# A change to a kernel

A Trainium2 kernel in Tile. Each change is traced through the code before it is run; then its result is given, and at the end why.

## The kernel

This version passes the check below.

~~~python
from contextlib import ExitStack
import concourse.bass as bass
import concourse.tile as tile
from concourse import mybir
from concourse.masks import make_identity
from concourse._compat import with_exitstack
F32 = mybir.dt.float32
U8 = mybir.dt.uint8
AF = mybir.ActivationFunctionType
ALU = mybir.AluOpType
AX = mybir.AxisListType
PSUM = bass.MemoryType.PSUM
P = 128
EPS = 1e-5
MASKED = 3.0e38
FLOOR = -1.0e38
TINY = 1.0e-30
@with_exitstack
def xattn_ffn_kernel(
    ctx: ExitStack,
    tc: tile.TileContext,
    x: bass.AP,
    ctxT: bass.AP,
    mask: bass.AP,
    pbias: bass.AP,
    lnw: bass.AP,
    wqT: bass.AP,
    wkT: bass.AP,
    wvT: bass.AP,
    woT: bass.AP,
    wgT: bass.AP,
    wuT: bass.AP,
    wdT: bass.AP,
    ag: bass.AP,
    au: bass.AP,
    ad: bass.AP,
    out: bass.AP,
):
    nc = tc.nc
    B, S, D = x.shape
    H = pbias.shape[0]
    INTER = wgT.shape[1]
    T = B * S
    DC = D // P
    GH = 4
    NG = H // GH
    GW = GH * P
    TH = T // 512
    NI = (INTER + P - 1) // P
    assert S == P and D == 512 and T == 1024
    HC = DC // 2
    HW = GW // 2
    ADD, SUB = ALU.add, ALU.subtract
    def pools(stack):
        def pool(name, bufs=1, **kw):
            return stack.enter_context(tc.tile_pool(name=name, bufs=bufs, **kw))
        return pool
    pool = pools(ctx)
    const = pool("const")
    dram = pool("dram", space=bass.MemoryType.DRAM)
    attn = ExitStack()
    pool = pools(attn)
    wpool = pool("wpool", 4)
    spool = pool("spool", 2)
    toks = pool("toks")
    acts = pool("acts", 19)
    work = pool("work", 2, side="right")
    small = pool("small", 4, side="right")
    ps = pool("psA", 2, space=PSUM)
    def load_w(name, src, eng=None):
        t = wpool.tile([P, DC, GW], F32, tag="w", name=name)
        (eng or nc.sync).dma_start(t, src.rearrange("(c p) n -> p c n", p=P))
        return t
    def load_kv(g):
        cols = bass.ts(g, GW)
        wk = load_w(f"wk{g}", wkT[:, cols], nc.scalar if g == 0 else None)
        return wk, load_w(f"wv{g}", wvT[:, cols])
    def load_q(g):
        return load_w(f"wq{g}", wqT[:, bass.ts(g, GW)])
    ctx_sb = toks.tile([P, DC + 3, T], F32, tag="ctx", name="ctx_sb")
    for cs in (slice(HC, DC), slice(0, HC)):
        for th in range(TH):
            nc.sync.dma_start(
                ctx_sb[:, cs, bass.ts(th, 512)],
                ctxT[cs.start * P : cs.stop * P, bass.ts(th, 512)].rearrange(
                    "(c p) t -> p c t", p=P
                ),
            )
    x_in = [acts.tile([P, 2, D], F32, tag="a", name=f"x_{i}") for i in range(B // 2)]
    parked = [dram.tile([P, D], F32, name=f"parked_{b}") for b in range(B)]
    for b in range(B):
        nc.gpsimd.dma_start(x_in[b // 2][:, b % 2, :], x[b])
    kv_w = {0: load_kv(0)}
    q_w = {0: load_q(0)}
    lnw_sb = const.tile([P, DC], F32, name="lnw_sb")
    nc.sync.dma_start(lnw_sb, lnw.rearrange("(c p) -> p c", p=P))
    mask_u8 = const.tile([P, B, S], U8, name="mask_u8")
    nc.sync.dma_start(mask_u8, mask.rearrange("b q k -> q b k"))
    ident = const.tile([P, P], F32, name="ident")
    make_identity(nc, ident)
    mneg = const.tile([P, B, S], F32, name="mneg")
    nc.vector.tensor_scalar(mneg, mask_u8, 1.0, MASKED, ALU.subtract, ALU.mult)
    ag_sb = const.tile([P, NI], F32, name="ag_sb")
    au_sb = const.tile([P, NI], F32, name="au_sb")
    ad_sb = const.tile([P, D], F32, name="ad_sb")
    def rstd_of(dst, src, scale):
        nc.vector.tensor_scalar(dst, src, scale, EPS, ALU.mult, ALU.add)
        nc.scalar.activation(dst, dst, AF.Sqrt)
        nc.vector.reciprocal(dst, dst)
    def moments(mv, b, st, src):
        nc.vector.bn_stats(st, src)
        nc.vector.bn_aggr(mv[:, b, :], st)
    def transposed(y, b, dst, scale, tp):
        for c in range(DC):
            nc.tensor.transpose(tp[:, c, :], y[:, bass.ts(c, P)], ident)
        cols = dst[:, :DC, bass.ts(b, S)]
        if scale is None:
            nc.vector.tensor_copy(cols, tp)
        else:
            nc.vector.tensor_tensor(
                cols, tp, scale.unsqueeze(2).to_broadcast([P, DC, P]), ALU.mult
            )
    hT = toks.tile([P, DC + 3, T], F32, tag="hT", name="hT")
    mv1 = const.tile([P, B, 2], F32, name="mv1")
    def norm1(b):
        st = small.tile([P, nc.vector.BN_STATS_DIM], F32, tag="st", name=f"st_{b}")
        xb = x_in[b // 2][:, b % 2, :]
        moments(mv1, b, st, xb)
        rs = small.tile([P, 1], F32, tag="rs", name=f"rs_{b}")
        rstd_of(rs, mv1[:, b, 1:2], 1.0)
        y = work.tile([P, D], F32, tag="s", name=f"y_{b}", bufs=4)
        nc.vector.tensor_scalar(
            y, xb, mv1[:, b, 0:1], rs, ALU.subtract, ALU.mult
        )
        nc.gpsimd.tensor_tensor(xb, xb, y, ALU.add)
        nc.gpsimd.dma_start(parked[b], xb)
        sq = work.tile([P, D], F32, tag="aT", name=f"sq_{b}")
        ss = small.tile([P, 1], F32, tag="ss", name=f"ss_{b}")
        nc.scalar.activation(sq, y, AF.Square, accum_out=ss)
        rr = small.tile([P, 1], F32, tag="rr", name=f"rr_{b}")
        rstd_of(rr, ss, 1.0 / D)
        hn = work.tile([P, D], F32, tag="pT", name=f"hn_{b}")
        nc.vector.tensor_scalar_mul(hn, y, rr)
        transposed(hn, b, hT, lnw_sb, ps.tile([P, DC, P], F32, tag="pt", name="tp"))
    def sums_a(eng, a11, a12, a21, a22, s1, s2, s4):
        eng.tensor_tensor(s1, a21, a22, ADD)
        eng.tensor_tensor(s2, s1, a11, SUB)
        eng.tensor_tensor(a21, a11, a21, SUB)
        eng.tensor_tensor(s4, a12, s2, SUB)
        return {1: a11, 2: a12, 3: s4, 4: a22, 5: s1, 6: s2, 7: a21}
    def sums_b(eng, b11, b12, b21, b22, t1, t2, t4):
        eng.tensor_tensor(t1, b12, b11, SUB)
        eng.tensor_tensor(t2, b22, t1, SUB)
        eng.tensor_tensor(b12, b22, b12, SUB)
        eng.tensor_tensor(t4, b21, t2, SUB)
        return {1: b11, 2: b21, 3: b22, 4: t4, 5: t1, 6: t2, 7: b12}
    def combine_rows(name, w):
        a11, a12 = w[:, :HC, :HW], w[:, HC:, :HW]
        a21, a22 = w[:, :HC, HW:], w[:, HC:, HW:]
        s = spool.tile([P, 3, HC, HW], F32, tag="S", name=f"S_{name}")
        s1, s2, s4 = s[:, 0], s[:, 1], s[:, 2]
        return sums_a(nc.gpsimd, a11, a12, a21, a22, s1, s2, s4)
    def combine_tokens(src):
        b11, b12 = src[:, :HC, :512], src[:, :HC, 512:]
        b21, b22 = src[:, HC:DC, :512], src[:, HC:DC, 512:]
        t1, t2, t4 = (
            src[:, DC + i, :].rearrange("p (c n) -> p c n", c=HC) for i in range(3)
        )
        return sums_b(nc.vector, b11, b12, b21, b22, t1, t2, t4)
    def seven(name, tiles, product, part):
        def bank(i):
            return [
                ps.tile([P, 512], F32, tag="mm", name=f"mm_{name}_{i}_{t}") for t in tiles
            ]
        m = bank(2)
        for t in tiles:
            product(2, t, m[t], True)
            nc.scalar.copy(part(1, 1, t), m[t])
            yield
        m = bank(1)
        for t in tiles:
            product(1, t, m[t], True)
            nc.vector.tensor_tensor(part(1, 1, t), part(1, 1, t), m[t], ADD)
            yield
        for i, r, c in ((6, 1, 2), (7, 2, 2), (4, 2, 1)):
            for t in tiles:
                product(i, t, m[t], False)
                nc.scalar.copy(part(r, c, t), m[t])
                yield
        m = bank(5)
        for i, r, c in ((5, 2, 2), (3, 1, 2)):
            for t in tiles:
                product(i, t, m[t], i == 5)
                nc.vector.tensor_tensor(part(r, c, t), part(r, c, t), m[t], ADD)
                yield
    def project_T(name, w, src, heads):
        for j in range(GH):
            heads.append(acts.tile([P, T], F32, tag="a", name=f"{name}_{j}"))
        def product(i, t, out, first):
            for c in range(HC):
                nc.tensor.matmul(
                    out, w[i][:, c, bass.ts(t, P)], src[i][:, c, :],
                    start=(first and c == 0), stop=(c == HC - 1), skip_group_check=True,
                )
        def part(r, c, t):
            return heads[2 * (r - 1) + t][:, bass.ts(c - 1, 512)]
        yield from seven(name, range(2), product, part)
    def project_V(name, w, src, pairs):
        for i in range(B // 2):
            pairs.append(acts.tile([P, 2, GW], F32, tag="a", name=f"{name}_{i}"))
        def product(i, t, out, first):
            for k in range(2):
                for c in range(HC):
                    nc.tensor.matmul(
                        out[:, bass.ts(k, HW)],
                        src[i][:, c, bass.ts(2 * t + k, S)], w[i][:, c, :],
                        start=(first and k == 0 and c == 0), stop=(c == HC - 1),
                        skip_group_check=True,
                    )
        def part(r, c, t):
            return pairs[2 * (c - 1) + t][:, :, bass.ts(r - 1, HW)]
        yield from seven(name, range(2), product, part)
    def probabilities(g, b, qT, kT, pb):
        cols = bass.ts(b, S)
        n = f"{g}_{b}"
        s = work.tile([P, GH, S], F32, tag="s", name=f"s_{n}", bufs=4)
        nc.gpsimd.tensor_tensor(
            s, pb, mneg[:, b : b + 1, :].to_broadcast([P, GH, S]), ALU.add
        )
        sc = ps.tile([P, GH, S], F32, tag="sc", name=f"sc_{n}")
        for j in range(GH):
            nc.tensor.matmul(
                sc[:, j, :], qT[:, j, bass.ts(b % 2, S)], kT[j][:, cols], start=True, stop=True
            )
        nc.vector.tensor_tensor(s, sc, s, ALU.add)
        mx = small.tile([P, GH], F32, tag="mx", name=f"mx_{n}")
        nc.vector.tensor_reduce(mx, s, AX.X, ALU.max)
        nmx = small.tile([P, GH], F32, tag="nmx", name=f"nmx_{n}")
        nc.vector.tensor_scalar(nmx, mx, FLOOR, -1.0, ALU.max, ALU.mult)
        sm = small.tile([P, GH], F32, tag="sm", name=f"sm_{n}")
        for j in range(GH):
            nc.scalar.activation(
                s[:, j, :], s[:, j, :], AF.Exp,
                bias=nmx[:, j : j + 1], accum_out=sm[:, j : j + 1],
            )
        ri = small.tile([P, GH], F32, tag="ri", name=f"ri_{n}")
        nc.vector.tensor_scalar_max(ri, sm, TINY)
        nc.vector.reciprocal(ri, ri)
        nc.vector.tensor_tensor(
            s, s, ri.unsqueeze(2).to_broadcast([P, GH, S]), ALU.mult
        )
        return s
    def transpose_p(g, b, p):
        n = f"{g}_{b}"
        pt = ps.tile([P, GH, S], F32, tag="pt", name=f"pt_{n}")
        for j in range(GH):
            nc.tensor.transpose(pt[:, j, :], p[:, j, :], ident)
        pT = work.tile([P, GH, S], F32, tag="pT", name=f"pT_{n}")
        nc.scalar.copy(pT, pt)
        return pT
    att = [
        [dram.tile([P, 2, GH, S], F32, name=f"att_{g}_{i}") for i in range(B // 2)]
        for g in range(NG)
    ]
    def attend(g, b, pT, v):
        n = f"{g}_{b}"
        av = ps.tile([P, GH, S], F32, tag="av", name=f"av_{n}")
        for j in range(GH):
            nc.tensor.matmul(
                av[:, j, :], v[b // 2][:, b % 2, bass.ts(j, P)], pT[:, j, :],
                start=True, stop=True,
            )
        aT = work.tile([P, GH, S], F32, tag="aT", name=f"aT_{n}")
        nc.vector.tensor_copy(aT, av)
        nc.sync.dma_start(att[g][b // 2][:, b % 2], aT)
    pend = []
    def advance(lag):
        while len(pend) > lag:
            g, b, p, v = pend.pop(0)
            attend(g, b, transpose_p(g, b, p), v)
    def kv(g, out):
        wk, wv = kv_w.pop(g)
        kT, v = [], []
        out[g] = kT, v
        yield from project_T(f"k{g}", combine_rows(f"k{g}", wk), ctx_t, kT)
        yield from project_V(f"v{g}", combine_rows(f"v{g}", wv), ctx_t, v)
    queries = [dram.tile([P, GH, T], F32, name=f"queries_{g}") for g in range(NG)]
    ctx_t = combine_tokens(ctx_sb)
    kvs = {}
    for n, _ in enumerate(kv(0, kvs)):
        if n % 2 == 1 and n < 2 * B:
            norm1(n // 2)
    h_t = combine_tokens(hT)
    nf = INTER // P
    for t, src in ((ag_sb, ag), (au_sb, au)):
        nc.sync.dma_start(t[:, :nf], src[: nf * P].rearrange("(c p) -> p c", p=P))
        if INTER % P:
            nc.sync.dma_start(t[: INTER % P, nf : nf + 1], src[nf * P :].unsqueeze(1))
    nc.sync.dma_start(ad_sb, ad.partition_broadcast(P))
    for g in range(NG):
        if g + 1 < NG:
            q_w[g + 1] = load_q(g + 1)
        else:
            kv_w[1] = load_kv(1)
        heads = []
        for _ in project_T(f"q{g}", combine_rows(f"q{g}", q_w.pop(g)), h_t, heads):
            pass
        for j in range(GH):
            nc.sync.dma_start(queries[g][:, j, :], heads[j])
    def load_bias(g):
        pb = work.tile([P, GH, S], F32, tag="pb", name=f"pb{g}")
        nc.sync.dma_start(pb, pbias[g * GH : (g + 1) * GH].rearrange("h q k -> q h k"))
        return pb
    def load_queries(g, i):
        q = acts.tile([P, GH, 2 * S], F32, tag="a", name=f"q_{g}_{i}")
        nc.sync.dma_start(q, queries[g][:, :, bass.ts(i, 2 * S)])
        return q
    todo = [(g, i) for g in range(NG) for i in range(B // 2)]
    biases, ahead = {0: load_bias(0)}, {}
    for n in todo[:2]:
        ahead[n] = load_queries(*n)
    for g in range(NG):
        kT, v = kvs.pop(g)
        pb = biases.pop(g)
        if g + 1 < NG:
            biases[g + 1] = load_bias(g + 1)
        if g + 2 < NG:
            kv_w[g + 2] = load_kv(g + 2)
        products = kv(g + 1, kvs) if g + 1 < NG else iter(())
        for b in range(B):
            if b % 2 == 0:
                qT = ahead.pop((g, b // 2))
                at = todo.index((g, b // 2)) + 2
                if at < len(todo):
                    ahead[todo[at]] = load_queries(*todo[at])
            pend.append((g, b, probabilities(g, b, qT, kT, pb), v))
            advance(2)
            for _ in range(4 if b % 2 else 3):
                next(products, None)
    advance(0)
    attn.close()
    outp, ffn = ExitStack(), ExitStack()
    pool = pools(outp)
    wos = pool("wos", NG, reuse_waits="tile")
    ats = pool("ats", 5, reuse_waits="tile")
    keep = pools(ffn)("keep", side="right", reuse_waits="tile")
    work = pool("work3", 2, side="right", reuse_waits="tile")
    ps = pool("psO", 7, space=PSUM, reuse_waits="tile")
    h2T = keep.tile([P, DC, T], F32, name="h2T")
    x1 = keep.tile([P, B, D], F32, name="x1")
    for b in range(B):
        nc.sync.dma_start(x1[:, b, :], parked[b])
    mv2 = const.tile([P, B, 2], F32, name="mv2")
    rs2 = const.tile([P, B], F32, name="rs2")
    wo_t = []
    for g in range(NG):
        w = wos.tile([P, GH, D], F32, tag="w", name=f"wo{g}")
        nc.sync.dma_start(w, woT[bass.ts(g, GW), :].rearrange("(c p) n -> p c n", p=P))
        t = wos.tile([P, 3, HC, HW], F32, tag="T", name=f"T_o{g}")
        wo_t.append(sums_b(
            nc.gpsimd, w[:, :HC, :HW], w[:, :HC, HW:], w[:, HC:, :HW], w[:, HC:, HW:],
            t[:, 0], t[:, 1], t[:, 2],
        ))
    def attended(g, i):
        a = ats.tile([P, 2, GH, S], F32, tag="a", name=f"a_{g}_{i}")
        nc.sync.dma_start(a, att[g][i])
        s = ats.tile([P, 3, HC, S], F32, tag="S", name=f"S_a{g}_{i}")
        return sums_a(
            nc.vector, a[:, 0, :HC], a[:, 0, HC:], a[:, 1, :HC], a[:, 1, HC:],
            s[:, 0], s[:, 1], s[:, 2],
        )
    for i in range(B // 2):
        banks = [ps.tile([P, 2, HW], F32, tag="m", name=f"m{k}_{i}") for k in range(4)]
        m = {n: banks[k // 2][:, k % 2, :] for k, n in enumerate((1, 2, 6, 7, 4, 5, 3))}
        for g in range(NG):
            sa = attended(g, i)
            for k, n in enumerate((1, 2, 6, 7, 4, 5, 3)):
                for c in range(HC):
                    nc.tensor.matmul(
                        m[n], sa[n][:, c, :], wo_t[g][n][:, c, :],
                        start=(g == 0 and c == 0 and k % 2 == 0),
                        stop=(g == NG - 1 and c == HC - 1), skip_group_check=True,
                    )
        r1, r2 = x1[:, 2 * i, :], x1[:, 2 * i + 1, :]
        u = work.tile([P, 3, HW], F32, tag="u", name=f"u_{i}")
        nc.scalar.copy(u[:, 0], m[1])
        nc.vector.tensor_tensor(u[:, 1], u[:, 0], m[6], ADD)
        nc.vector.tensor_tensor(u[:, 2], u[:, 1], m[7], ADD)
        nc.vector.tensor_tensor(r1[:, :HW], r1[:, :HW], m[2], ADD)
        nc.gpsimd.tensor_tensor(r1[:, :HW], r1[:, :HW], u[:, 0], ADD)
        nc.vector.tensor_tensor(r1[:, HW:], r1[:, HW:], m[5], ADD)
        nc.vector.tensor_tensor(r1[:, HW:], r1[:, HW:], m[3], ADD)
        nc.gpsimd.tensor_tensor(r1[:, HW:], r1[:, HW:], u[:, 1], ADD)
        nc.vector.tensor_tensor(r2, r2, banks[2][:].rearrange("p a n -> p (a n)"), ADD)
        nc.vector.tensor_tensor(
            r2.rearrange("p (a n) -> p a n", a=2), r2.rearrange("p (a n) -> p a n", a=2),
            u[:, 2:3].to_broadcast([P, 2, HW]), ADD,
        )
        for b in (2 * i, 2 * i + 1):
            st = work.tile([P, nc.vector.BN_STATS_DIM], F32, tag="st", name=f"st2_{b}")
            moments(mv2, b, st, x1[:, b, :])
        pair = slice(2 * i, 2 * i + 2)
        rstd_of(rs2[:, pair], mv2[:, pair, 1], 1.0)
        for b in (2 * i, 2 * i + 1):
            y = work.tile([P, D], F32, tag="y", name=f"y2_{b}")
            nc.vector.tensor_scalar(
                y, x1[:, b, :], mv2[:, b, 0:1], rs2[:, b : b + 1], ALU.subtract, ALU.mult
            )
            transposed(
                y, b, h2T, None, ps.tile([P, DC, P], F32, tag="tp", name="tp2", bufs=1)
            )
    outp.close()
    pool = pools(ffn)
    fw = pool("fw", reuse_waits="tile")
    acts = pool("act", NI, reuse_waits="tile")
    work = pool("work4", 2, side="right", reuse_waits="tile")
    ps = pool("psF", 2, space=PSUM, reuse_waits="tile")
    NB = (INTER + GW - 1) // GW
    def load_gate_up(i):
        c0, n = i * GW, min(GW, INTER - i * GW)
        tiles = []
        for nm, src in (("wg", wgT), ("wu", wuT)):
            t = fw.tile([P, DC, GW], F32, tag="w", name=f"{nm}_{i}", bufs=4)
            nc.sync.dma_start(
                t[:, :, :n], src[:, c0 : c0 + n].rearrange("(c p) n -> p c n", p=P)
            )
            tiles.append(t)
        return tiles
    def load_down():
        t = fw.tile([P, NI, D], F32, tag="wd", name="wd")
        full = INTER // P
        nc.sync.dma_start(t[:, :full, :], wdT[: full * P, :].rearrange("(c p) n -> p c n", p=P))
        if INTER % P:
            nc.sync.dma_start(t[: INTER % P, full, :], wdT[full * P :, :])
        return t
    gate_up = [load_gate_up(0)]
    wd = load_down()
    act = []
    for ic in range(NI):
        m = min(P, INTER - ic * P)
        if ic % GH == 0 and ic // GH + 1 < NB:
            gate_up.append(load_gate_up(ic // GH + 1))
        wg, wu = gate_up[ic // GH]
        wc = slice((ic % GH) * P, (ic % GH) * P + m)
        act.append(acts.tile([P, T], F32, tag="a", name=f"act_{ic}"))
        for th in range(TH):
            cols = bass.ts(th, 512)
            gp = ps.tile([P, 512], F32, tag="mm", name=f"gp_{th}_{ic}")
            for c in range(DC):
                nc.tensor.matmul(
                    gp[:m], wg[:, c, wc], h2T[:, c, cols], start=(c == 0), stop=(c == DC - 1)
                )
            up = ps.tile([P, 512], F32, tag="up", name=f"up_{th}_{ic}")
            for c in range(DC):
                nc.tensor.matmul(
                    up[:m], wu[:, c, wc], h2T[:, c, cols], start=(c == 0), stop=(c == DC - 1)
                )
            sg = work.tile([P, 512], F32, tag="pT", name=f"sg_{th}_{ic}")
            nc.scalar.activation(sg[:m], gp[:m], AF.Sigmoid, scale=ag_sb[:m, ic : ic + 1])
            nc.vector.scalar_tensor_tensor(
                sg[:m], gp[:m], ag_sb[:m, ic : ic + 1], sg[:m], ALU.mult, ALU.mult
            )
            nc.vector.scalar_tensor_tensor(
                act[ic][:m, cols], up[:m], au_sb[:m, ic : ic + 1], sg[:m], ALU.mult, ALU.mult
            )
    for b in range(B):
        o = ps.tile([P, D], F32, tag="o", name=f"dn_{b}")
        for ic in range(NI):
            m = min(P, INTER - ic * P)
            nc.tensor.matmul(
                o, act[ic][:m, bass.ts(b, S)], wd[:m, ic, :],
                start=(ic == 0), stop=(ic == NI - 1),
            )
        r = work.tile([P, D], F32, tag="aT", name=f"r_{b}")
        nc.vector.tensor_tensor(r, o, ad_sb, ALU.mult)
        nc.vector.tensor_tensor(r, r, x1[:, b, :], ALU.add)
        nc.sync.dma_start(out[b], r)
    ffn.close()
_OUT = ((8, 128, 512), 'float32')
def kernel(**inputs):
    import numpy as _np
    import concourse.bacc as _bacc
    import concourse.tile as _tile
    from concourse import mybir as _mybir
    from concourse.bass_utils import run_bass_kernel_spmd as _run
    a = {k: _np.asarray(v) for k, v in inputs.items()}
    c = a["ctx_4096"]
    laid = {
        "x": a["x"],
        "ctxT": c.reshape(-1, c.shape[-1]).T,
        "mask": a["mask_BxSxS2_bk0"],
        "pbias": a["L0_xattn_position_bias"],
        "lnw": a["L0_xattn_ln_weight"],
        "wqT": a["L0_xattn_w_q"].T,
        "wkT": a["L0_xattn_w_k"].T,
        "wvT": a["L0_xattn_w_v"].T,
        "woT": a["L0_xattn_w_out"].T,
        "wgT": a["L0_ffn_Wg"].T,
        "wuT": a["L0_ffn_Wu"].T,
        "wdT": a["L0_ffn_Wd"].T,
        "ag": a["L0_ffn_ag"],
        "au": a["L0_ffn_au"],
        "ad": a["L0_ffn_ad"],
    }
    nc = _bacc.Bacc("TRN2", target_bir_lowering=False, num_devices=1)
    arrays, args = {}, []
    for name, v in laid.items():
        v = _np.ascontiguousarray(v)
        arrays[f"in_{name}_dram"] = v
        args.append(nc.dram_tensor(f"in_{name}_dram", v.shape, _mybir.dt.from_np(v.dtype), kind="ExternalInput").ap())
    args.append(nc.dram_tensor("out_0_dram", _OUT[0], _mybir.dt.from_np(_np.dtype(_OUT[1])), kind="ExternalOutput").ap())
    with _tile.TileContext(nc) as tc:
        xattn_ffn_kernel(tc, *args)
    r = _run(nc, [arrays], core_ids=[0])
    return r.results[0]["out_0_dram"]
~~~

## The check

Each version is built for the chip and then run in the instruction-level simulator with its race detector on. The run must end, and the outputs must be finite and agree with the reference within bounds. A version can fail by a data race, a semaphore race, a deadlock, NaN or inf, wrong values, a read of memory that it has not written, or a refusal by the build. The simulator fills memory that was never written with NaN and refuses most reads of bytes that still belong to an earlier tile. Tile gives a tile its slot at its first write; tiles of one tag take their slots in the order in which the code first writes them, while other ready work may be reordered; a deadlock over slots is found when the kernel is built. The race detector takes semaphore waits and drains, with what follows from them, as order. Queue order serves between TensorE's matmuls and transposes, except in the row-tile case below; on another engine it does not order a compute instruction's write after an earlier compute instruction's read, whatever the distance. It also counts as data races, when nothing orders them, two engines on one PSUM bank and 32-partition quadrant, reads included; two matmuls from different row tiles of one tiling mode into one bank and quadrant; and two Pool instructions in which different Q7 cores both read or both write the same 16 partitions, the cores being counted from each operand's start partition. A wait on an engine's compute instruction covers its earlier compute instructions. Most reads of SBUF or PSUM bytes last written under another tensor's name are refused, padding included.

## Change 1, to the kernel above

~~~diff
--- before.py
+++ after.py
@@ -1,3 +1,4 @@
+import itertools
 from contextlib import ExitStack
 import concourse.bass as bass
 import concourse.tile as tile
@@ -58,39 +59,47 @@
     pool = pools(ctx)
     const = pool("const")
     dram = pool("dram", space=bass.MemoryType.DRAM)
-    attn = ExitStack()
-    pool = pools(attn)
-    wpool = pool("wpool", 4)
-    spool = pool("spool", 2)
-    toks = pool("toks")
-    acts = pool("acts", 19)
-    work = pool("work", 2, side="right")
-    small = pool("small", 4, side="right")
-    ps = pool("psA", 2, space=PSUM)
-    def load_w(name, src, eng=None):
+    acts = pool("acts", 19, reuse_waits="tile")
+    work = pool("work", 2, side="right", reuse_waits="tile")
+    small = pool("small", 4, side="right", reuse_waits="tile")
+    proj, rows, attn = ExitStack(), ExitStack(), ExitStack()
+    toks = pools(proj)("toks", reuse_waits="tile")
+    spool = pools(proj)("spool", 2, reuse_waits="tile")
+    wpool = pools(proj)("wpool", 4, reuse_waits="tile")
+    hpool = pools(rows)("hpool", side="right", reuse_waits="tile")
+    ps = pools(attn)("psA", 2, space=PSUM)
+    def load_w(name, src):
         t = wpool.tile([P, DC, GW], F32, tag="w", name=name)
-        (eng or nc.sync).dma_start(t, src.rearrange("(c p) n -> p c n", p=P))
+        nc.sync.dma_start(t, src.rearrange("(c p) n -> p c n", p=P))
         return t
     def load_kv(g):
         cols = bass.ts(g, GW)
-        wk = load_w(f"wk{g}", wkT[:, cols], nc.scalar if g == 0 else None)
-        return wk, load_w(f"wv{g}", wvT[:, cols])
+        return load_w(f"wk{g}", wkT[:, cols]), load_w(f"wv{g}", wvT[:, cols])
     def load_q(g):
         return load_w(f"wq{g}", wqT[:, bass.ts(g, GW)])
     ctx_sb = toks.tile([P, DC + 3, T], F32, tag="ctx", name="ctx_sb")
-    for cs in (slice(HC, DC), slice(0, HC)):
-        for th in range(TH):
-            nc.sync.dma_start(
-                ctx_sb[:, cs, bass.ts(th, 512)],
-                ctxT[cs.start * P : cs.stop * P, bass.ts(th, 512)].rearrange(
-                    "(c p) t -> p c t", p=P
-                ),
-            )
+    wk0 = wpool.tile([P, DC, GW], F32, tag="w", name="wk0")
+    wv0 = wpool.tile([P, DC, GW], F32, tag="w", name="wv0")
+    def load_part(eng, t, src, fh, cols):
+        eng.dma_start(
+            t[:, bass.ts(fh, HC), cols],
+            src[bass.ts(fh, D // 2), cols].rearrange("(c p) n -> p c n", p=P),
+        )
+    lo, hi, both = slice(0, HW), slice(HW, GW), slice(0, GW)
+    for fh in (1, 0):
+        load_part(nc.scalar, wk0, wkT, fh, lo)
+        load_part(nc.sync, ctx_sb, ctxT, fh, slice(0, 512))
+    for fh in (1, 0):
+        load_part(nc.scalar, wv0, wvT, fh, lo)
+        load_part(nc.sync, ctx_sb, ctxT, fh, slice(512, T))
+        load_part(nc.scalar, wk0, wkT, fh, hi)
+    for fh in (1, 0):
+        load_part(nc.scalar, wv0, wvT, fh, hi)
+    kv_w = {0: (wk0, wv0)}
     x_in = [acts.tile([P, 2, D], F32, tag="a", name=f"x_{i}") for i in range(B // 2)]
     parked = [dram.tile([P, D], F32, name=f"parked_{b}") for b in range(B)]
     for b in range(B):
-        nc.gpsimd.dma_start(x_in[b // 2][:, b % 2, :], x[b])
-    kv_w = {0: load_kv(0)}
+        nc.sync.dma_start(x_in[b // 2][:, b % 2, :], x[b])
     q_w = {0: load_q(0)}
     lnw_sb = const.tile([P, DC], F32, name="lnw_sb")
     nc.sync.dma_start(lnw_sb, lnw.rearrange("(c p) -> p c", p=P))
@@ -110,17 +119,16 @@
     def moments(mv, b, st, src):
         nc.vector.bn_stats(st, src)
         nc.vector.bn_aggr(mv[:, b, :], st)
-    def transposed(y, b, dst, scale, tp):
+    def transposed(y, cols, scale, tp):
         for c in range(DC):
             nc.tensor.transpose(tp[:, c, :], y[:, bass.ts(c, P)], ident)
-        cols = dst[:, :DC, bass.ts(b, S)]
         if scale is None:
             nc.vector.tensor_copy(cols, tp)
         else:
             nc.vector.tensor_tensor(
                 cols, tp, scale.unsqueeze(2).to_broadcast([P, DC, P]), ALU.mult
             )
-    hT = toks.tile([P, DC + 3, T], F32, tag="hT", name="hT")
+    hT = hpool.tile([P, DC + 3, T], F32, tag="hT", name="hT")
     mv1 = const.tile([P, B, 2], F32, name="mv1")
     def norm1(b):
         st = small.tile([P, nc.vector.BN_STATS_DIM], F32, tag="st", name=f"st_{b}")
@@ -140,18 +148,20 @@
         rr = small.tile([P, 1], F32, tag="rr", name=f"rr_{b}")
         rstd_of(rr, ss, 1.0 / D)
         hn = work.tile([P, D], F32, tag="pT", name=f"hn_{b}")
-        nc.vector.tensor_scalar_mul(hn, y, rr)
-        transposed(hn, b, hT, lnw_sb, ps.tile([P, DC, P], F32, tag="pt", name="tp"))
+        nc.scalar.activation(hn, y, AF.Copy, scale=rr)
+        transposed(
+            hn, hT[:, :DC, bass.ts(b, S)], lnw_sb, ps.tile([P, DC, P], F32, tag="pt", name="tp")
+        )
     def sums_a(eng, a11, a12, a21, a22, s1, s2, s4):
         eng.tensor_tensor(s1, a21, a22, ADD)
         eng.tensor_tensor(s2, s1, a11, SUB)
         eng.tensor_tensor(a21, a11, a21, SUB)
         eng.tensor_tensor(s4, a12, s2, SUB)
         return {1: a11, 2: a12, 3: s4, 4: a22, 5: s1, 6: s2, 7: a21}
-    def sums_b(eng, b11, b12, b21, b22, t1, t2, t4):
+    def sums_b(eng, b11, b12, b21, b22, t1, t2, t4, eng3=None):
         eng.tensor_tensor(t1, b12, b11, SUB)
         eng.tensor_tensor(t2, b22, t1, SUB)
-        eng.tensor_tensor(b12, b22, b12, SUB)
+        (eng3 or eng).tensor_tensor(b12, b22, b12, SUB)
         eng.tensor_tensor(t4, b21, t2, SUB)
         return {1: b11, 2: b21, 3: b22, 4: t4, 5: t1, 6: t2, 7: b12}
     def combine_rows(name, w):
@@ -166,11 +176,11 @@
         t1, t2, t4 = (
             src[:, DC + i, :].rearrange("p (c n) -> p c n", c=HC) for i in range(3)
         )
-        return sums_b(nc.vector, b11, b12, b21, b22, t1, t2, t4)
-    def seven(name, tiles, product, part):
+        return sums_b(nc.vector, b11, b12, b21, b22, t1, t2, t4, nc.gpsimd)
+    def seven(name, tiles, product, part, tag):
         def bank(i):
             return [
-                ps.tile([P, 512], F32, tag="mm", name=f"mm_{name}_{i}_{t}") for t in tiles
+                ps.tile([P, 512], F32, tag=tag, name=f"mm_{name}_{i}_{t}") for t in tiles
             ]
         m = bank(2)
         for t in tiles:
@@ -204,8 +214,8 @@
                 )
         def part(r, c, t):
             return heads[2 * (r - 1) + t][:, bass.ts(c - 1, 512)]
-        yield from seven(name, range(2), product, part)
-    def project_V(name, w, src, pairs):
+        yield from seven(name, range(2), product, part, "mm")
+    def project_V(name, w, src, pairs, tag="mm"):
         for i in range(B // 2):
             pairs.append(acts.tile([P, 2, GW], F32, tag="a", name=f"{name}_{i}"))
         def product(i, t, out, first):
@@ -219,7 +229,7 @@
                     )
         def part(r, c, t):
             return pairs[2 * (c - 1) + t][:, :, bass.ts(r - 1, HW)]
-        yield from seven(name, range(2), product, part)
+        yield from seven(name, range(2), product, part, tag)
     def probabilities(g, b, qT, kT, pb):
         cols = bass.ts(b, S)
         n = f"{g}_{b}"
@@ -282,14 +292,22 @@
         wk, wv = kv_w.pop(g)
         kT, v = [], []
         out[g] = kT, v
-        yield from project_T(f"k{g}", combine_rows(f"k{g}", wk), ctx_t, kT)
-        yield from project_V(f"v{g}", combine_rows(f"v{g}", wv), ctx_t, v)
+        keys = project_T(f"k{g}", combine_rows(f"k{g}", wk), ctx_t, kT)
+        if g:
+            yield from keys
+            yield from project_V(f"v{g}", combine_rows(f"v{g}", wv), ctx_t, v)
+        else:
+            yield from itertools.islice(keys, 4)
+            values = project_V(f"v{g}", combine_rows(f"v{g}", wv), ctx_t, v, "sc")
+            yield from itertools.islice(values, 4)
+            yield from keys
+            yield from values
     queries = [dram.tile([P, GH, T], F32, name=f"queries_{g}") for g in range(NG)]
     ctx_t = combine_tokens(ctx_sb)
     kvs = {}
     for n, _ in enumerate(kv(0, kvs)):
-        if n % 2 == 1 and n < 2 * B:
-            norm1(n // 2)
+        if n % 2 == 1 and 5 <= n < 5 + 2 * B:
+            norm1((n - 5) // 2)
     h_t = combine_tokens(hT)
     nf = INTER // P
     for t, src in ((ag_sb, ag), (au_sb, au)):
@@ -307,6 +325,29 @@
             pass
         for j in range(GH):
             nc.sync.dma_start(queries[g][:, j, :], heads[j])
+    rows.close()
+    outp = ExitStack()
+    wos = pools(outp)("wosA", 2, side="right", reuse_waits="tile")
+    wo_t = {}
+    def load_wo(g):
+        src = woT[bass.ts(g, GW), :].rearrange("(c p) n -> p c n", p=P)
+        if g == NG - 1:
+            up, dn, t12, t4 = (
+                acts.tile([P, 2, D], F32, tag="a", name=f"wo{g}_{k}") for k in range(4)
+            )
+            nc.sync.dma_start(up, src[:, :HC])
+            nc.sync.dma_start(dn, src[:, HC:])
+            t1, t2, t4 = (
+                t.rearrange("p (c n) -> p c n", c=HC) for t in (t12[:, 0], t12[:, 1], t4[:, 0])
+            )
+        else:
+            w = wos.tile([P, GH, D], F32, tag="w", name=f"wo{g}")
+            nc.sync.dma_start(w, src)
+            t = wos.tile([P, 3, HC, HW], F32, tag="T", name=f"T_o{g}")
+            up, dn, t1, t2, t4 = w[:, :HC], w[:, HC:], t[:, 0], t[:, 1], t[:, 2]
+        wo_t[g] = sums_b(
+            nc.gpsimd, up[:, :, :HW], up[:, :, HW:], dn[:, :, :HW], dn[:, :, HW:], t1, t2, t4
+        )
     def load_bias(g):
         pb = work.tile([P, GH, S], F32, tag="pb", name=f"pb{g}")
         nc.sync.dma_start(pb, pbias[g * GH : (g + 1) * GH].rearrange("h q k -> q h k"))
@@ -327,65 +368,56 @@
         if g + 2 < NG:
             kv_w[g + 2] = load_kv(g + 2)
         products = kv(g + 1, kvs) if g + 1 < NG else iter(())
+        if g in (1, 2):
+            load_wo(g - 1)
+        if g == NG - 1:
+            proj.close()
+            wos = pools(outp)("wosB", NG - 3, reuse_waits="tile")
         for b in range(B):
             if b % 2 == 0:
                 qT = ahead.pop((g, b // 2))
                 at = todo.index((g, b // 2)) + 2
                 if at < len(todo):
                     ahead[todo[at]] = load_queries(*todo[at])
+            if g == NG - 1 and b < NG - 2:
+                load_wo(b + 2)
             pend.append((g, b, probabilities(g, b, qT, kT, pb), v))
             advance(2)
             for _ in range(4 if b % 2 else 3):
                 next(products, None)
     advance(0)
     attn.close()
-    outp, ffn = ExitStack(), ExitStack()
-    pool = pools(outp)
-    wos = pool("wos", NG, reuse_waits="tile")
-    ats = pool("ats", 5, reuse_waits="tile")
-    keep = pools(ffn)("keep", side="right", reuse_waits="tile")
-    work = pool("work3", 2, side="right", reuse_waits="tile")
     ps = pool("psO", 7, space=PSUM, reuse_waits="tile")
-    h2T = keep.tile([P, DC, T], F32, name="h2T")
-    x1 = keep.tile([P, B, D], F32, name="x1")
-    for b in range(B):
-        nc.sync.dma_start(x1[:, b, :], parked[b])
     mv2 = const.tile([P, B, 2], F32, name="mv2")
     rs2 = const.tile([P, B], F32, name="rs2")
-    wo_t = []
-    for g in range(NG):
-        w = wos.tile([P, GH, D], F32, tag="w", name=f"wo{g}")
-        nc.sync.dma_start(w, woT[bass.ts(g, GW), :].rearrange("(c p) n -> p c n", p=P))
-        t = wos.tile([P, 3, HC, HW], F32, tag="T", name=f"T_o{g}")
-        wo_t.append(sums_b(
-            nc.gpsimd, w[:, :HC, :HW], w[:, :HC, HW:], w[:, HC:, :HW], w[:, HC:, HW:],
-            t[:, 0], t[:, 1], t[:, 2],
-        ))
     def attended(g, i):
-        a = ats.tile([P, 2, GH, S], F32, tag="a", name=f"a_{g}_{i}")
+        a = acts.tile([P, 2, GH, S], F32, tag="a", name=f"a_{g}_{i}")
         nc.sync.dma_start(a, att[g][i])
-        s = ats.tile([P, 3, HC, S], F32, tag="S", name=f"S_a{g}_{i}")
+        s = acts.tile([P, 3, HC, S], F32, tag="a", name=f"S_a{g}_{i}")
         return sums_a(
             nc.vector, a[:, 0, :HC], a[:, 0, HC:], a[:, 1, :HC], a[:, 1, HC:],
             s[:, 0], s[:, 1], s[:, 2],
         )
-    for i in range(B // 2):
+    def out_products(i, order):
         banks = [ps.tile([P, 2, HW], F32, tag="m", name=f"m{k}_{i}") for k in range(4)]
         m = {n: banks[k // 2][:, k % 2, :] for k, n in enumerate((1, 2, 6, 7, 4, 5, 3))}
-        for g in range(NG):
+        for g in order:
             sa = attended(g, i)
             for k, n in enumerate((1, 2, 6, 7, 4, 5, 3)):
                 for c in range(HC):
                     nc.tensor.matmul(
                         m[n], sa[n][:, c, :], wo_t[g][n][:, c, :],
-                        start=(g == 0 and c == 0 and k % 2 == 0),
-                        stop=(g == NG - 1 and c == HC - 1), skip_group_check=True,
+                        start=(g == order[0] and c == 0 and k % 2 == 0),
+                        stop=(g == order[-1] and c == HC - 1), skip_group_check=True,
                     )
-        r1, r2 = x1[:, 2 * i, :], x1[:, 2 * i + 1, :]
-        u = work.tile([P, 3, HW], F32, tag="u", name=f"u_{i}")
+        return m, banks
+    def residual(i, xs, m, banks):
+        r1, r2 = xs[:, 0, :], xs[:, 1, :]
+        u = work.tile([P, 2, HW], F32, tag="s", name=f"u_{i}", bufs=4)
+        w = work.tile([P, HW], F32, tag="s", name=f"u7_{i}", bufs=4)
         nc.scalar.copy(u[:, 0], m[1])
         nc.vector.tensor_tensor(u[:, 1], u[:, 0], m[6], ADD)
-        nc.vector.tensor_tensor(u[:, 2], u[:, 1], m[7], ADD)
+        nc.vector.tensor_tensor(w, u[:, 1], m[7], ADD)
         nc.vector.tensor_tensor(r1[:, :HW], r1[:, :HW], m[2], ADD)
         nc.gpsimd.tensor_tensor(r1[:, :HW], r1[:, :HW], u[:, 0], ADD)
         nc.vector.tensor_tensor(r1[:, HW:], r1[:, HW:], m[5], ADD)
@@ -394,27 +426,24 @@
         nc.vector.tensor_tensor(r2, r2, banks[2][:].rearrange("p a n -> p (a n)"), ADD)
         nc.vector.tensor_tensor(
             r2.rearrange("p (a n) -> p a n", a=2), r2.rearrange("p (a n) -> p a n", a=2),
-            u[:, 2:3].to_broadcast([P, 2, HW]), ADD,
-        )
-        for b in (2 * i, 2 * i + 1):
-            st = work.tile([P, nc.vector.BN_STATS_DIM], F32, tag="st", name=f"st2_{b}")
-            moments(mv2, b, st, x1[:, b, :])
+            w.unsqueeze(1).to_broadcast([P, 2, HW]), ADD,
+        )
+    def norm2(i, xs, h2):
+        for k in range(2):
+            st = small.tile([P, nc.vector.BN_STATS_DIM], F32, tag="st", name=f"st2_{i}_{k}")
+            moments(mv2, 2 * i + k, st, xs[:, k, :])
         pair = slice(2 * i, 2 * i + 2)
         rstd_of(rs2[:, pair], mv2[:, pair, 1], 1.0)
-        for b in (2 * i, 2 * i + 1):
-            y = work.tile([P, D], F32, tag="y", name=f"y2_{b}")
+        for k in range(2):
+            b = 2 * i + k
+            y = work.tile([P, D], F32, tag="aT", name=f"y2_{b}")
             nc.vector.tensor_scalar(
-                y, x1[:, b, :], mv2[:, b, 0:1], rs2[:, b : b + 1], ALU.subtract, ALU.mult
+                y, xs[:, k, :], mv2[:, b, 0:1], rs2[:, b : b + 1], ALU.subtract, ALU.mult
             )
             transposed(
-                y, b, h2T, None, ps.tile([P, DC, P], F32, tag="tp", name="tp2", bufs=1)
-            )
-    outp.close()
-    pool = pools(ffn)
-    fw = pool("fw", reuse_waits="tile")
-    acts = pool("act", NI, reuse_waits="tile")
-    work = pool("work4", 2, side="right", reuse_waits="tile")
-    ps = pool("psF", 2, space=PSUM, reuse_waits="tile")
+                y, h2[:, :, bass.ts(k, S)], None,
+                ps.tile([P, DC, P], F32, tag="tp", name="tp2", bufs=1),
+            )
     NB = (INTER + GW - 1) // GW
     def load_gate_up(i):
         c0, n = i * GW, min(GW, INTER - i * GW)
@@ -433,38 +462,54 @@
         if INTER % P:
             nc.sync.dma_start(t[: INTER % P, full, :], wdT[full * P :, :])
         return t
-    gate_up = [load_gate_up(0)]
-    wd = load_down()
-    act = []
-    for ic in range(NI):
+    x1, h2T = [], []
+    for i in range(B // 2):
+        last = i + 1 == B // 2
+        m, banks = out_products(i, [2, 3, 4, 5, 6, 7, 0, 1] if last else list(range(NG)))
+        x1.append(acts.tile([P, 2, D], F32, tag="a", name=f"x1_{i}"))
+        for k in range(2):
+            nc.sync.dma_start(x1[i][:, k, :], parked[2 * i + k])
+        h2T.append(acts.tile([P, DC, 2 * S], F32, tag="a", name=f"h2T_{i}"))
+        if last:
+            outp.close()
+            fw = pool("fw", reuse_waits="tile")
+            gate_up = [load_gate_up(0), load_gate_up(1)]
+            wd = load_down()
+        residual(i, x1[i], m, banks)
+        norm2(i, x1[i], h2T[i])
+    act = [None] * NI
+    for ic, th in sorted(
+        ((ic, th) for ic in range(NI) for th in range(TH)), key=lambda n: (n[0] + 2 * n[1], n[1])
+    ):
         m = min(P, INTER - ic * P)
-        if ic % GH == 0 and ic // GH + 1 < NB:
-            gate_up.append(load_gate_up(ic // GH + 1))
+        if th == 0 and ic % GH == 2 and ic // GH + 2 < NB:
+            gate_up.append(load_gate_up(ic // GH + 2))
         wg, wu = gate_up[ic // GH]
         wc = slice((ic % GH) * P, (ic % GH) * P + m)
-        act.append(acts.tile([P, T], F32, tag="a", name=f"act_{ic}"))
-        for th in range(TH):
-            cols = bass.ts(th, 512)
-            gp = ps.tile([P, 512], F32, tag="mm", name=f"gp_{th}_{ic}")
-            for c in range(DC):
-                nc.tensor.matmul(
-                    gp[:m], wg[:, c, wc], h2T[:, c, cols], start=(c == 0), stop=(c == DC - 1)
-                )
-            up = ps.tile([P, 512], F32, tag="up", name=f"up_{th}_{ic}")
-            for c in range(DC):
-                nc.tensor.matmul(
-                    up[:m], wu[:, c, wc], h2T[:, c, cols], start=(c == 0), stop=(c == DC - 1)
-                )
-            sg = work.tile([P, 512], F32, tag="pT", name=f"sg_{th}_{ic}")
-            nc.scalar.activation(sg[:m], gp[:m], AF.Sigmoid, scale=ag_sb[:m, ic : ic + 1])
-            nc.vector.scalar_tensor_tensor(
-                sg[:m], gp[:m], ag_sb[:m, ic : ic + 1], sg[:m], ALU.mult, ALU.mult
-            )
-            nc.vector.scalar_tensor_tensor(
-                act[ic][:m, cols], up[:m], au_sb[:m, ic : ic + 1], sg[:m], ALU.mult, ALU.mult
-            )
+        if th == 0:
+            act[ic] = acts.tile([P, T], F32, tag="a", name=f"act_{ic}")
+        up_gate = []
+        for w, nm in ((wg, "gp"), (wu, "up")):
+            o = ps.tile([P, 512], F32, tag="m", name=f"{nm}_{th}_{ic}")
+            for k in range(2):
+                for c in range(DC):
+                    nc.tensor.matmul(
+                        o[:m, bass.ts(k, 2 * S)], w[:, c, wc], h2T[2 * th + k][:, c, :],
+                        start=(c == 0 and k == 0), stop=(c == DC - 1), skip_group_check=True,
+                    )
+            up_gate.append(o)
+        gp, up = up_gate
+        sg = work.tile([P, 512], F32, tag="pT", name=f"sg_{th}_{ic}")
+        nc.scalar.activation(sg[:m], gp[:m], AF.Sigmoid, scale=ag_sb[:m, ic : ic + 1])
+        nc.vector.scalar_tensor_tensor(
+            sg[:m], gp[:m], ag_sb[:m, ic : ic + 1], sg[:m], ALU.mult, ALU.mult
+        )
+        nc.vector.scalar_tensor_tensor(
+            act[ic][:m, bass.ts(th, 512)], up[:m], au_sb[:m, ic : ic + 1], sg[:m],
+            ALU.mult, ALU.mult,
+        )
     for b in range(B):
-        o = ps.tile([P, D], F32, tag="o", name=f"dn_{b}")
+        o = ps.tile([P, D], F32, tag="m", name=f"dn_{b}")
         for ic in range(NI):
             m = min(P, INTER - ic * P)
             nc.tensor.matmul(
@@ -473,9 +518,8 @@
             )
         r = work.tile([P, D], F32, tag="aT", name=f"r_{b}")
         nc.vector.tensor_tensor(r, o, ad_sb, ALU.mult)
-        nc.vector.tensor_tensor(r, r, x1[:, b, :], ALU.add)
+        nc.vector.tensor_tensor(r, r, x1[b // 2][:, b % 2, :], ALU.add)
         nc.sync.dma_start(out[b], r)
-    ffn.close()
 _OUT = ((8, 128, 512), 'float32')
 def kernel(**inputs):
     import numpy as _np
~~~

### Trace

1. Hunks in diff order.
   - `import itertools` is added.
   - Pools: `acts`, `work` and `small` move to `ctx`. `toks`, `spool` and `wpool` go to `proj`, `hpool` (right) to `rows`, `psA` to `attn`.
   - Loads: `wk0`, `wv0` and `ctx_sb` arrive in parts on the scalar and sync queues, and `x_in` on sync.
   - `transposed` takes the destination view, `hT` lives in `hpool`, and `hn` comes from `activation(AF.Copy, scale=rr)`.
   - `sums_b` gains `eng3`, `seven` gains `tag`, `project_V` may use "sc".
   - `kv(0)` interleaves keys and values, and `norm1` runs at n = 5..19.
   - `wosA`, `load_wo` and `wosB` are new; wo7 lies in `acts`.
   - Output phase: `attended`, `x1` and `h2T` use `acts`; `u`/`w` use tag "s"; the last pair has another group order.
   - FFN: (ic, th) are skewed, gate/up matmuls are split in two halves of a bank, all PSUM uses tag "m", and act tiles are in the same `acts` pool.

2. Initial loads. `load_part` writes `t[:, bass.ts(fh, HC), cols]` from `src[bass.ts(fh, D // 2), cols]`. For fh=1 that is chunks 2..3 from rows 256..511; for fh=0, chunks 0..1 from rows 0..255. `wk0` gets lo and hi for both fh, `wv0` likewise, and `ctx_sb` gets 0:512 and 512:T for both. Every byte read by the combinations is written, and chunks DC..DC+2 are written by t1, t2 and t4 first. Columns 0..511 are group 0. Closed.

3. Space, first phase. Per partition `toks` was 2 × 7×1024×4 = 57344 bytes; it is now 28672, with 28672 more in `hpool`. `acts` 19×4096, `wpool` 4×8192, `spool` 2×6144, `work` (4+2+2+2)×2048, `small` and `const` are unchanged. The peak equals the old one.

4. Space, later. `wosA` holds 2×(8192+6144) = 28672, exactly what `hpool` freed on the right. `proj.close()` frees 28672+12288+32768 = 73728 on the left. The order `[2, 3, 4, 5, 6, 7, 0, 1]` names eight groups, so NG=8 and `wosB` needs 5×14336 = 71680. It fits. `fw` follows after `wosB` closes: 32768 plus 2048 per NI chunk, with `acts` still present. With NI=11 that is 55296 bytes, less than the 73728 left free on that side.

5. Closing of pools with live tiles. Is `ctx_t` or a weight still needed when `proj.close()` runs at g=7? One `seven` yields 2+2+6+4 = 14 times, so `kv` yields 28. The b loop makes 4×3+4×4 = 28 `next` calls, and the work precedes each yield. So kv(7) is fully emitted at g=6, and at g=7 `products` is `iter(())`. `hT` was last read by the q projections, before `rows.close()`. The new pools carry `reuse_waits="tile"`. Stack order per side holds: `hpool` is on top on the right, then `wosA`; `wpool` on the left, then `wosB`. Closed.

6. `kv(0)`. `islice(keys, 4)` consumes exactly four yields: products 2 and 1, leaving the mm pair open with product 1. The values then use "sc", so they do not wait for mm slots. Four value yields, ten keys, ten values make 28. `S_k0` and `S_v0` occupy both `spool` slots; `S_q0` comes after both. The open mm banks are untouched while paused: `norm1` uses "pt". The start flag clears only its own bank, and a 2 KiB tile owns a bank, so partial sums survive. `norm1` at n=5,7,...,19 gives b=0..7, all before `combine_tokens(hT)`.

7. `eng3`: GpSimd does `b12 = b22 - b12` in place, while VectorE's t1 read the old b12. Could that race? Both accesses name the same tile, so the tracked write-after-read gives a semaphore wait. Operands are SBUF, starting at partition 0, so the Q7 cores keep their own partitions. t2 and t4 do not read b12. Product 7 reads the new value. Closed.

8. `nc.scalar.activation(hn, y, AF.Copy, scale=rr)`. The Trainium skill's ScalarE page allows a `[128,1]` pointer scale, and the function gives y×rr. `rr` is a [P,1] tile and `rr` was already accepted as a tile operand by `tensor_scalar_mul`; whether the scale argument treats it equally is not shown. A small build risk stays open.

9. `acts` slots, attention. At g, b even: kT and v of g (8), growing kT and v of g+1 (8), and three query tiles make 19. At the start of the next g only `v[3]` of the old g lags; with 8 current, 3 queries and 2 new heads that is 14. At g=7 no g+1 tiles exist, so wo7's four give 8+3+4 = 15 at b=5. No block.

10. `load_wo`. g=1 and g=2 write wo0 and wo1; g=7, b=0..5 write wo2..wo7. wo2..6 fill five `wosB` slots. wo7: `up` is [P,2,512], chunks 0..1, `dn` chunks 2..3. `t12[:, 0]` is [P,512], viewed as [P,2,256]. The seven terms match the old ones. The closure reads the rebound `wos`. All eight entries exist before `out_products(0)`.

11. Output phase. Each i takes 4 of 7 "m" banks plus one "tp": eight banks in all. The starts at even k use `g == order[0]`; odd k shares the bank after its clear and overwrites first. Term 3 alone has k=6, even. For i=3 the first g is 2, and flags follow. Slots: wo7 4, x1 and h2T of earlier i 6, leaving 9 for `attended`, which needs 2. `h2T_i` is first written before `a_0_{i+1}`; its inputs depend only on earlier tiles. No cycle. `S` is 3072 bytes in a 4096 slot and reads only its written bytes.

12. `residual`: `w.unsqueeze(1).to_broadcast([P, 2, HW])` is [P,2,256], equal to the old u[:,2:3]. GpSimd operands are SBUF. Each VectorE add has one PSUM input. `norm2` writes both 128-column halves of the four chunks of `h2T_i`.

13. FFN slots. x1 (4) and h2T (4) stay live, and every act tile stays live until the down product. 8+NI must be at most 19, so NI must be at most 11. INTER is not printed. The `INTER % P` branches and D=512 fit a width near 8/3·D (1365, NI=11), where the total is exactly 19. A larger NI would stop at a slot wait, since h2T is needed by every ic. The deciding value is left out; the exact fit and the deliberate merge favour 11, but that is not proof.

14. FFN weights. The order is (0,0),(1,0),(2,0),(0,1),(3,0),(1,1)... The load of gate_up[2] stands at (2,0), before later uses of wg_0 through (3,1). Can its slot wait block them? Those uses need only h2T, act, "m" and pT tiles, none behind that load; the sync queue carries only it until `out`. Its first reader is ic=8. Closed. With NB=3, ic=6 loads nothing more.

15. FFN PSUM. `start=(c == 0 and k == 0)` clears the bank in the written quadrants. k=1 finds clear bits and overwrites columns 256..511, then accumulates, as the Trainium skill's PSUM page describes. k=0 columns are complete and not cleared. For m below 128 both halves write the same partitions. `h2T[2 * th + k]` covers tokens 512·th+256·k, which matches act columns. Two "m" tiles per step out of seven suffice. VectorE and ScalarE reads of gp are ordered by same-tile tracking.

16. Weighing. No race, stale read or wrong index was found. The riskiest access is the act tiles sharing 19 slots with x1 and h2T; it closes only with NI=11 on `acts = pool("acts", 19, ...)`. Lesser doubt lies in the tile passed as `scale=rr`. The forecast is a pass, with a slot deadlock as the chief alternative.

Verdict before the run: it passes the check (chance of passing: 80 in 100).

### Result

The version passed the check.

## Why change 1 passed

A near version deadlocked:

~~~text
DeadlockException: Deadlock detected!
Tile S_q0_542 (needed by I-543, InstTensorTensor from kernel.py::156) is waiting for a slot of tag 'S' of pool 'spool' (bufs=2); all of that tag's slots are held by S_k0_181, S_v0_206.
Tile mm_v0_2_0_215 (needed by I-217, InstMatmult from kernel.py::224) is waiting for a slot of tag 'mm' of pool 'psA' (bufs=2); all of that tag's slots are held by mm_k0_1_0_198, mm_k0_1_1_199.
Tile wq2_603 (needed by I-604, InstDMACopy from kernel.py::73) is waiting for a slot of tag 'w' of pool 'wpool' (bufs=4); all of that tag's slots are held by wk0_85, wq0_119, wq1_540, wv0_86.
[cut]
~~~

From that version to this one:

~~~diff
--- before.py
+++ after.py
@@ -178,8 +178,8 @@
         )
         return sums_b(nc.vector, b11, b12, b21, b22, t1, t2, t4, nc.gpsimd)
-    def seven(name, tiles, product, part):
+    def seven(name, tiles, product, part, tag):
         def bank(i):
             return [
-                ps.tile([P, 512], F32, tag="mm", name=f"mm_{name}_{i}_{t}") for t in tiles
+                ps.tile([P, 512], F32, tag=tag, name=f"mm_{name}_{i}_{t}") for t in tiles
             ]
         m = bank(2)
@@ -215,6 +215,6 @@
         def part(r, c, t):
             return heads[2 * (r - 1) + t][:, bass.ts(c - 1, 512)]
-        yield from seven(name, range(2), product, part)
-    def project_V(name, w, src, pairs):
+        yield from seven(name, range(2), product, part, "mm")
+    def project_V(name, w, src, pairs, tag="mm"):
         for i in range(B // 2):
             pairs.append(acts.tile([P, 2, GW], F32, tag="a", name=f"{name}_{i}"))
@@ -230,5 +230,5 @@
         def part(r, c, t):
             return pairs[2 * (c - 1) + t][:, :, bass.ts(r - 1, HW)]
-        yield from seven(name, range(2), product, part)
+        yield from seven(name, range(2), product, part, tag)
     def probabilities(g, b, qT, kT, pb):
         cols = bass.ts(b, S)
@@ -299,5 +299,5 @@
         else:
             yield from itertools.islice(keys, 4)
-            values = project_V(f"v{g}", combine_rows(f"v{g}", wv), ctx_t, v)
+            values = project_V(f"v{g}", combine_rows(f"v{g}", wv), ctx_t, v, "sc")
             yield from itertools.islice(values, 4)
             yield from keys
~~~

The easiest place to break is `kv(0)`. `itertools.islice(keys, 4)` stops the key generator just after product 1, and `seven` then reuses the same `m = bank(1)` for products 6, 7 and 4. So both "mm" slots stay taken while `values` starts.

In this version `project_V(..., ctx_t, v, "sc")` gives the values their own two slots. They pause in turn holding the "sc" pair. The keys then finish in "mm", and the values finish in "sc". `norm1` uses "pt", and the attention scores ask for "sc" only after `kv(0)` ends.

The near version left the values on "mm". Its message shows `mm_v0_2_0_215` waiting while `mm_k0_1_0_198` and `mm_k0_1_1_199` hold both slots. Those are released only after key products traced behind the values' first four. The waits of `S_q0_542` on `S_k0_181` and `S_v0_206`, and of `wq2_603` in 'wpool', are likely consequences, since the held tiles belong to stalled projections. Why the key products that would free the `mm` slots were not moved ahead is not said in the message, which is cut.

The rule is that a tag's slots go out in code order of first write and are freed after the last use. The order of first writes comes from the check's text, and the message agrees with the whole rule.

On a chip. No chip run of this version is shown, and a pass in the simulator leaves that open.

The trace in hindsight. Step 6 decided it: "The values then use "sc", so they do not wait for mm slots". It gave the true cause.

Step 9, "8+3+4 = 15 at b=5": false. Only `q_7_2` and `q_7_3` are live then, so the bound is 8+2+4 = 14, still below 19.

Step 12, "Each VectorE add has one PSUM input": false. The last add takes `r2` and `w`, both SBUF, so it has none.

Step 13 rested on the unprinted INTER and guessed NI=11. Steps 4 and 14 used that guess too, as NI=11 and NB=3. Its bound, with "A larger NI would stop at a slot wait", and step 16's "closes only with NI=11" are false: `h2T[0]` and `h2T[1]` are last read by the th=0 matmuls of the last ic, before that ic's act tile is first written, so NI=12 would still find a slot, and a smaller NI needs fewer. The pass settles that the act tiles fit the 19 slots in the build. It also settles the doubt in step 8 over `scale=rr`.

To carry over. When two generators that keep PSUM tiles across a yield are interleaved, list the slots that each holds at every pause and check that the other's next first write does not need a tag whose slots are all held.
